# A change to a kernel

A Trainium2 kernel in Tile for eight cores. Each change is traced through the code before it is run; then its result is given, and at the end why.

## The inputs

From the reference program:

~~~python
kernel_name = 'mk_vit_tower_d1_tok_img1024_r4_4554fd'
~~~

The reference program's inputs, by name, type and shape, before any split over the cores:

~~~text
x: bfloat16 [16, 5, 128, 128]
L0_tok_W: bfloat16 [320, 256]
L0_tok_gamma: bfloat16 [256]
L0_attn_Wq: bfloat16 [256, 1024]
L0_attn_Wk: bfloat16 [256, 1024]
L0_attn_Wv: bfloat16 [256, 1024]
L0_attn_Wg: bfloat16 [256, 1024]
L0_attn_Wa: bfloat16 [256, 16]
L0_attn_ba: bfloat16 [16]
L0_attn_Wo: bfloat16 [1024, 256]
L0_attn_gn_w: bfloat16 [1024]
L0_attn_gn_b: bfloat16 [1024]
L0_ffn_w_router: bfloat16 [256, 8]
L0_ffn_w1: bfloat16 [8, 256, 1024]
L0_ffn_b1: bfloat16 [8, 1024]
L0_ffn_w2: bfloat16 [8, 1024, 256]
L0_ffn_b2: bfloat16 [8, 256]
~~~

## The kernel

This version passes the check below.

~~~python
import ml_dtypes
import numpy as np
from concourse import bass, mybir
AF = mybir.ActivationFunctionType
ALU = mybir.AluOpType
BF = mybir.dt.bfloat16
F32 = mybir.dt.float32
C = 112
def input_shard_spec():
    return {"x": (("core_a", "core_b", "hbm"), None, None, None)}
def kernel(tc, ins, outs):
    nc = tc.nc
    full = lambda a: a[tuple(slice(None) for _ in a.shape)]
    ins = {k: full(a) for k, a in ins.items()}
    out = full(outs[0])
    x = ins["x"]
    ii = np.arange(128)
    ident_np = np.eye(128, dtype=np.float32)
    bones_np = np.kron(np.eye(2, dtype=np.float32), np.full((64, 64), 1.0 / 128, np.float32))
    icol_np = (1 + ii[:, None]).astype(np.float32)
    mask_np = np.where(ii[:, None] > ii[None, :], np.float32(-1e30), np.float32(0.0))
    tri_np = (ii[:, None] <= ii[None, :]).astype(np.float32)
    iota_np = np.broadcast_to(1 + ii[None, :], (128, 128)).astype(np.float32)
    cf_d = nc.inline_tensor(np.concatenate([ident_np, bones_np, icol_np, np.kron(np.eye(16), np.ones((8, 1)))], axis=1).astype(np.float32), name="cst_f")
    cb_d = nc.inline_tensor(
        np.concatenate([ident_np, mask_np, mask_np, tri_np, iota_np, np.ones((128, 128), np.float32)], axis=1).astype(ml_dtypes.bfloat16),
        name="cst_b",
    )
    with (
        tc.manual_schedule(engines={mybir.EngineType.PE, mybir.EngineType.Activation, mybir.EngineType.DVE, mybir.EngineType.Pool, mybir.EngineType.SP}),
        tc.sbuf_pool(name="const", bufs=1) as cp,
        tc.sbuf_pool(name="wts", bufs=1) as wp,
        tc.sbuf_pool(name="act", bufs=1) as ap,
        tc.sbuf_pool(name="work", bufs=3) as wk,
        tc.tile_pool(name="dram", bufs=2, space=bass.MemoryType.DRAM) as dp,
        tc.psum_pool(name="psA", bufs=3) as psA,
        tc.psum_pool(name="psB", bufs=2) as psB,
        tc.psum_pool(name="psC", bufs=1) as psC,
    ):
        xt = ap.tile([80, 2, 2048], BF, name="xt", tag="th")
        wt = wp.tile([80, 4, 256], BF, name="wt")
        cb = cp.tile([128, 768], BF, name="cb")
        cf = cp.tile([128, 273], F32, name="cf")
        gam = cp.tile([128, 256], BF, name="gam")
        warm = cp.tile([128, 512], BF, name="warm")
        nc.vector.memset(warm[:], 0.0)
        engs = [nc.sync, nc.scalar]
        wsrc = ins["L0_tok_W"].rearrange("(ci j) d -> ci j d", j=8)
        def load_x(b, c, g, eng):
            src = x[b, c].rearrange("(hp i) w -> i hp w", i=8)
            dst = xt[g * 40 + c * 8 : g * 40 + c * 8 + 8, b].rearrange("p (hp w) -> p hp w", w=128)
            eng.dma_start(out=dst[:, :, 0 : 128 - g], in_=src[:, :, g:128])
        nc.gpsimd.dma_start(out=gam[:], in_=ins["L0_tok_gamma"].unsqueeze(0).to_broadcast([128, 256]))
        for g in range(2):
            nc.gpsimd.dma_start(out=wt[g * 40 : g * 40 + 40], in_=wsrc[:, g::2, :])
        for b in range(2):
            for c in range(5):
                for g in range(2):
                    load_x(b, c, g, nc.gpsimd if b == 1 and c == 4 else (nc.sync, nc.scalar)[g])
        nc.scalar.dma_start(out=cb[:], in_=cb_d[:, :])
        wa = wp.tile([128, 2, 32], BF, name="wa")
        nc.vector.memset(wa[:], 0.0)
        nc.sync.dma_start(out=wa[:, :, 0:16], in_=ins["L0_attn_Wa"].rearrange("(k p) n -> p k n", p=128))
        ba_p = cp.tile([1, 32], BF, name="ba_p")
        nc.vector.memset(ba_p[:], 0.0)
        nc.sync.dma_start(out=ba_p[:, 0:16], in_=ins["L0_attn_ba"].unsqueeze(0))
        nc.scalar.dma_start(out=cf[:], in_=cf_d[:, :])
        vec = cp.tile([80, 128], BF, name="vec")
        nc.scalar.dma_start(out=vec[0:64, :], in_=ins["L0_ffn_b1"].rearrange("e (m p) -> (e m) p", p=128))
        nc.scalar.dma_start(out=vec[64:72, :], in_=ins["L0_attn_gn_w"].rearrange("(m p) -> m p", p=128))
        nc.scalar.dma_start(out=vec[72:80, :], in_=ins["L0_attn_gn_b"].rearrange("(m p) -> m p", p=128))
        wr_b = cp.tile([128, 2, 8], BF, name="wr_b")
        nc.scalar.dma_start(out=wr_b[:], in_=ins["L0_ffn_w_router"].rearrange("(k p) n -> p k n", p=128))
        b2_b = cp.tile([8, 256], BF, name="b2_b")
        nc.scalar.dma_start(out=b2_b[:], in_=ins["L0_ffn_b2"][:, :])
        wq = {}
        for nm in ("Wq", "Wk", "Wv", "Wg"):
            wq[nm] = wp.tile([128, 2, 1024], BF, name="w_" + nm)
            nc.sync.dma_start(out=wq[nm][:], in_=ins["L0_attn_" + nm].rearrange("(k p) n -> p k n", p=128))
        wo = wp.tile([128, 8, 256], BF, name="wo")
        w1 = wp.tile([128, 8, 2, 1024], BF, name="w1")
        w2 = wp.tile([128, 8, 8, 256], BF, name="w2")
        def load_late():
            nc.sync.dma_start(out=wo[:], in_=ins["L0_attn_Wo"].rearrange("(m p) n -> p m n", p=128))
            for e in range(8):
                nc.sync.dma_start(out=w1[:, e], in_=ins["L0_ffn_w1"][e].rearrange("(k p) n -> p k n", p=128))
                nc.sync.dma_start(out=w2[:, e], in_=ins["L0_ffn_w2"][e].rearrange("(m p) n -> p m n", p=128))
        identf, bones, icol, hmask = cf[:, 0:128], cf[:, 128:256], cf[:, 256:257], cf[:, 257:273]
        identb, maskb, tri = cb[:, 0:128], cb[:, 128:384].rearrange("p (a c) -> p a c", a=2), cb[:, 384:512]
        iota, onesb = cb[:, 512 : 512 + C], cb[:, 640:768]
        nhalf = cp.tile([128, 8], F32, name="nhalf")
        nc.gpsimd.memset(nhalf[:], -0.5)
        LR = ap.tile([128, 2, 2, 256], BF, name="LR")
        pc6 = ap.tile([64, 8, 2, 256], BF, name="pc6", tag="oT")
        nc.vector.memset(pc6[:, 0:6], 1.0)
        nc.vector.memset(pc6[:, 6:8], 0.0)
        ones = cp.tile([64, 256], F32, name="ones")
        nc.vector.memset(ones[:], 1.0)
        gnw = cp.tile([128, 2, 8], F32, name="gnw")
        b1f = cp.tile([128, 8, 8], F32, name="b1f")
        wrf = cp.tile([128, 2, 8], F32, name="wrf")
        def prep_vec():
            vps = psA.tile([128, 80], BF, name="vps", tag="ps")
            nc.tensor.transpose(vps[:], vec[:], identb[0:80, 0:80])
            nc.vector.tensor_copy(b1f[:].rearrange("p e m -> p (e m)"), vps[:, 0:64])
            nc.vector.tensor_scalar_mul(gnw[:].rearrange("p a m -> p (a m)"), vps[:, 64:80], 0.5)
        h = ap.tile([128, 4, 256], F32, name="h")
        xnT = ap.tile([128, 2, 512], BF, name="xnT")
        qk = ap.tile([128, 8, 2, 512], BF, name="qk")
        v = ap.tile([128, 4, 1024], BF, name="v")
        th = ap.tile([128, 8, 512], BF, name="th")
        oT = ap.tile([128, 8, 512], BF, name="oT", tag="oT")
        D = [ap.tile([128, 16, 384], BF, name=f"D{b}") for b in range(2)]
        def rstd(dst, var):
            nc.gpsimd.tensor_tensor(dst, var, nhalf[:, 0:1], ALU.pow)
        def center_router():
            cps = psA.tile([128, 8], F32, name="cps", tag="ps")
            for k in range(2):
                nc.tensor.matmul(cps[:], onesb, wr_b[:, k, :], start=(k == 0), stop=(k == 1))
            for k in range(2):
                nc.vector.scalar_tensor_tensor(wrf[:, k, :], cps[:], -1.0 / 256, wr_b[:, k, :], ALU.mult, ALU.add)
        def warm_pe(n):
            wps = psC.tile([128, 512], F32, name="wmp", tag="acc")
            for _ in range(n):
                nc.tensor.matmul(wps[:], warm[:, 0:128], warm[:], start=True, stop=True)
        emb = {}
        def embed_mm(b):
            e2_ps = psB.tile([128, 2, 512], F32, name="e_ps", tag="psb")
            for i in range(2):
                for s in range(4):
                    nc.tensor.matmul(e2_ps[:, i, 0:256], xt[:, b, i * 1024 + 2 * s : i * 1024 + 2 * s + 1017 : 8], wt[:, s, :], start=(s == 0), stop=(s == 3))
            emb[b] = e2_ps
        def embed_st(b):
            st = wk.tile([128, 2, 6], F32, name="st", bufs=2)
            for i in range(2):
                nc.vector.bn_stats(st[:, i], emb[b][:, i, 0:256])
            emb[b] = emb[b], st
        def embed_front(b):
            e2_ps, st = emb[b]
            mv = wk.tile([128, 2, 2], F32, name="mv", bufs=2)
            ve = wk.tile([128, 2], F32, name="ve", bufs=2)
            us = []
            for i in range(2):
                nc.vector.bn_aggr(mv[:, i], st[:, i])
            for i in range(2):
                u = wk.tile([128, 256], F32, name="u", tag="u", bufs=4)
                us.append(u)
                nc.vector.scalar_tensor_tensor(u[:], e2_ps[:, i, 0:256], mv[:, i, 0:1], gam[:], ALU.subtract, ALU.mult)
            nc.vector.tensor_scalar_add(ve[:], mv[:, :, 1], 1e-5)
            st2 = wk.tile([128, 2, 6], F32, name="st2", bufs=2)
            mv2 = wk.tile([128, 2, 2], F32, name="mv2", bufs=2)
            w_ = wk.tile([128, 2], F32, name="w_", bufs=2)
            for i in range(2):
                nc.vector.bn_stats(st2[:, i], us[i][:])
            for i in range(2):
                nc.vector.bn_aggr(mv2[:, i], st2[:, i])
            nc.vector.scalar_tensor_tensor(w_[:], ve[:], 1e-5, mv2[:, :, 1], ALU.mult, ALU.add)
            r1 = wk.tile([128, 2], F32, name="r1", bufs=2)
            s2 = wk.tile([128, 2], F32, name="s2", bufs=2)
            nc.gpsimd.tensor_tensor(s2[:], w_[:], nhalf[:, 0:2], ALU.pow)
            nc.gpsimd.tensor_tensor(r1[:], ve[:], nhalf[:, 0:2], ALU.pow)
            emb[b] = us, mv2, s2, r1
        def embed_back(b):
            us, mv2, s2, r1 = emb[b]
            xns = []
            for i in range(2):
                xn = wk.tile([128, 256], BF, name="xn")
                xns.append(xn)
                nc.vector.tensor_scalar(xn[:], us[i][:], mv2[:, i, 0:1], s2[:, i : i + 1], ALU.subtract, ALU.mult)
            x_ps = psA.tile([128, 2, 2, 128], BF, name="x_ps", tag="ps")
            for i in range(2):
                for k in range(2):
                    nc.tensor.transpose(x_ps[:, k, i, :], xns[i][:, k * 128 : k * 128 + 128], identb)
            (nc.scalar.copy if b == 0 else nc.vector.tensor_copy)(xnT[:, :, b * 256 : b * 256 + 256], x_ps[:].rearrange("p k i c -> p k (i c)"))
            for i in range(2):
                nc.gpsimd.tensor_scalar_mul(h[:, 2 * b + i, :], us[i][:], r1[:, i : i + 1])
        def decay_prep():
            a_ps = psA.tile([64, 256], F32, name="a_ps", tag="ps")
            for b in range(2):
                for k in range(2):
                    nc.tensor.matmul(a_ps[32 * b : 32 * b + 32, :], wa[:, k, :], xnT[:, k, b * 256 : b * 256 + 256], start=(k == 0), stop=False)
                nc.tensor.matmul(a_ps[32 * b : 32 * b + 32, :], ba_p[:], cb[0:1, 640:768].unsqueeze(1).to_broadcast([1, 2, 128]), start=False, stop=True)
            sp = wk.tile([64, 256], F32, name="sp", bufs=1)
            nc.scalar.activation(sp[:], a_ps[:], AF.Softplus)
            return sp
        def decay_chain(sp):
            cum = wk.tile([64, 256], F32, name="cum", bufs=1)
            nc.vector.tensor_tensor_scan(cum[:], ones[:], sp[:], 0.0, ALU.mult, ALU.add)
            res = wk.tile([64, 256], F32, name="res", bufs=1)
            nc.vector.tensor_copy(pc6[:, 0, 0], cum[:])
            nc.vector.tensor_tensor(res[:], cum[:], pc6[:, 0, 0], ALU.subtract)
            nc.vector.tensor_copy(pc6[:, 1, 0], res[:])
            nc.vector.tensor_tensor(res[:], res[:], pc6[:, 1, 0], ALU.subtract)
            nc.vector.tensor_copy(pc6[:, 2, 0], res[:])
            nc.vector.tensor_scalar_mul(pc6[:, 3:6, 1], pc6[:, 0:3, 0], -1.0)
            scr = dp.tile([2, 16, 8, 2, 256], BF, name="scr")
            for b in range(2):
                nc.sync.dma_start(out=scr[b], in_=pc6[32 * b : 32 * b + 16])
                nc.sync.dma_start(out=LR[:, b].rearrange("p l x -> p (l x)"), in_=scr[b].rearrange("h k l x -> (h k) (l x)"))
        Lh = {}
        def l_build(b, i, eng):
            Lh[b, i] = wk.tile([128, 2, 256], BF, name="Lh", bufs=6)
            for j in range(2):
                eng.tensor_scalar_mul(Lh[b, i][:, j, :], LR[:, b, 0, :], hmask[:, 2 * i + j : 2 * i + j + 1])
        def qk_mm(b, mp):
            bs = slice(b * 256, b * 256 + 256)
            p = psB.tile([128, 2, 512], F32, name="qk_ps", tag="psb")
            for j in range(2):
                m = 2 * mp + j
                for i, nm in enumerate(("Wq", "Wk")):
                    for k in range(2):
                        nc.tensor.matmul(p[:, j, i * 256 : i * 256 + 256], wq[nm][:, k, m * 128 : m * 128 + 128], xnT[:, k, bs], start=(k == 0), stop=(k == 1))
            nc.scalar.activation(qk[:, 2 * mp : 2 * mp + 2, :, bs], p[:].rearrange("p j (i x) -> p j i x", i=2), AF.Silu)
        def v_mm(t, hf, eng=None):
            p = psA.tile([128, 512], F32, name="v_ps", tag="ps")
            for k in range(2):
                nc.tensor.matmul(p[:], xnT[:, k, t * 128 : t * 128 + 128], wq["Wv"][:, k, hf * 512 : hf * 512 + 512], start=(k == 0), stop=(k == 1))
            (nc.scalar.copy if eng else nc.vector.tensor_copy)(v[:, t, hf * 512 : hf * 512 + 512], p[:])
        def g_mm(b, m):
            bs = slice(b * 256, b * 256 + 256)
            p = psA.tile([128, 512], F32, name="g_ps", tag="ps")
            for k in range(2):
                nc.tensor.matmul(p[:, 0:256], wq["Wg"][:, k, m * 128 : m * 128 + 128], xnT[:, k, bs], start=(k == 0), stop=(k == 1))
            nc.scalar.activation(th[:, m, bs], p[:, 0:256], AF.Tanh, scale=0.5)
            if b == 0:
                nc.gpsimd.tensor_scalar_add(th[:, m, bs], th[:, m, bs], 1.0)
        def d_pair(b, i):
            dps = [psA.tile([128, 512], F32, name="dps", tag="ps") for _ in range(2)]
            for j in range(2):
                dg = dps[j][:].rearrange("p (a c) -> p a c", c=256)[:, :, 0:128]
                Lt, Rt = Lh[b, i][:, j], LR[:, b, 1]
                nc.tensor.matmul(dg, identb, maskb, start=True, stop=False, skip_group_check=True)
                nc.tensor.matmul(dps[j][:, 0:256], Lt[:, 0:128], Rt[:, 0:256], start=False, stop=False, skip_group_check=True)
                nc.tensor.matmul(dps[j][:, 256:384], Lt[:, 128:256], Rt[:, 128:256], start=False, stop=True, skip_group_check=True)
            for j in range(2):
                nc.scalar.activation(D[b][:, 2 * i + j, :], dps[j][:, 0:384], AF.Exp)
        ost = {}
        As = {}
        def att_s0(b, m):
            bs = slice(b * 256, b * 256 + 256)
            if m == 0:
                ost[b] = wk.tile([128, 8, 6], F32, name="ost", bufs=2)
            sps = psB.tile([128, 2, 512], F32, name="sps", tag="psb")
            for hh in range(2):
                ps_ = slice(64 * hh, 64 * hh + 64)
                q_ = qk[ps_, m, 0, bs]
                k_ = qk[ps_, m, 1, bs]
                nc.tensor.matmul(sps[:, hh, 0:256], k_[:, 0:128], q_, start=True, stop=True)
                nc.tensor.matmul(sps[:, hh, 256:384], k_[:, 128:256], q_[:, 128:256], start=True, stop=True)
            As[b, m] = sps
        def att_s(b, m):
            att_s0(b, m)
            att_a(b, m)
        def att_a(b, m):
            sps = As[b, m]
            A = As[b, m] = wk.tile([128, 2, 384], BF, name="A")
            nc.vector.tensor_tensor(A[:], sps[:, :, 0:384], D[b][:, 2 * m : 2 * m + 2, :], ALU.mult)
        def att_o(b, m):
            bs = slice(b * 256, b * 256 + 256)
            A = As[b, m]
            ops = (psC if b == 0 else psA).tile([128, 512], F32, name="ops", tag="acc" if b == 0 else "ps")
            for hh in range(2):
                hd = 2 * m + hh
                po = slice(64 * hh, 64 * hh + 64)
                nc.tensor.matmul(ops[po, 0:256], v[:, 2 * b, hd * 64 : hd * 64 + 64], A[:, hh, 0:256], start=True, stop=False, skip_group_check=True)
                nc.tensor.matmul(ops[po, 128:256], v[:, 2 * b + 1, hd * 64 : hd * 64 + 64], A[:, hh, 256:384], start=False, stop=True, skip_group_check=True)
            nc.scalar.copy(oT[:, m, bs], ops[:, 0:256])
            nc.vector.bn_stats(ost[b][:, m, :], oT[:, m, bs])
        gn_st = {}
        def gn_a(b, g):
            bs = slice(b * 256, b * 256 + 256)
            ms = slice(4 * g, 4 * g + 4)
            o3 = ost[b][:, ms].rearrange("p m (e s) -> p e m s", s=3)
            Y = wk.tile([128, 2, 4, 2], F32, name="Y", bufs=2)
            nc.vector.tensor_copy(Y[:, :, :, 0], o3[:, :, :, 1])
            msq = wk.tile([128, 2, 4], F32, name="msq", bufs=2)
            nc.vector.tensor_tensor(msq[:], o3[:, :, :, 1], o3[:, :, :, 1], ALU.mult)
            nc.vector.scalar_tensor_tensor(Y[:, :, :, 1], o3[:, :, :, 2], 1.0 / 128, msq[:], ALU.mult, ALU.add)
            gn_st[b, g] = Y
        def gn_b(b, g):
            Y = gn_st[b, g]
            gps = psA.tile([128, 4, 2], F32, name="gps", tag="ps")
            for e in range(2):
                nc.tensor.matmul(gps[:].rearrange("p m s -> p (m s)"), bones, Y[:, e].rearrange("p m s -> p (m s)"), start=(e == 0), stop=(e == 1))
            gm = wk.tile([128, 4, 2], F32, name="gm", bufs=2)
            nc.vector.tensor_copy(gm[:], gps[:])
            gv = wk.tile([128, 4], F32, name="gv", bufs=2)
            nc.vector.tensor_tensor(gv[:], gm[:, :, 0], gm[:, :, 0], ALU.mult)
            nc.vector.scalar_tensor_tensor(gv[:], gm[:, :, 1], 1e-5, gv[:], ALU.add, ALU.subtract)
            gr = wk.tile([128, 4], F32, name="gr", bufs=2)
            nc.gpsimd.tensor_tensor(gr[:], gv[:], nhalf[:, 0:4], ALU.pow)
            gn_st[b, g] = gm, gr
        def gn_c(b, g):
            bs = slice(b * 256, b * 256 + 256)
            ms = slice(4 * g, 4 * g + 4)
            gm, gr = gn_st[b, g]
            gs = wk.tile([128, 4], F32, name="gs", bufs=2)
            nc.vector.tensor_tensor(gs[:], gr[:], gnw[:, 0, ms], ALU.mult)
            gb = wk.tile([128, 4], F32, name="gb", bufs=2)
            nc.vector.tensor_tensor(gb[:], gm[:, :, 0], gs[:], ALU.mult)
            nc.vector.tensor_tensor(gb[:], gnw[:, 1, ms], gb[:], ALU.subtract)
            ons = []
            for i in range(5):
                if i < 4:
                    on = wk.tile([128, 256], BF, name="on")
                    ons.append(on)
                    nc.vector.tensor_scalar(on[:], oT[:, 4 * g + i, bs], gs[:, i : i + 1], gb[:, i : i + 1], ALU.mult, ALU.add)
                if i:
                    m = 4 * g + i - 1
                    if b == 0:
                        nc.vector.tensor_tensor(oT[:, m, bs], th[:, m, bs], ons[i - 1][:], ALU.mult)
                    else:
                        nc.vector.scalar_tensor_tensor(oT[:, m, bs], th[:, m, bs], 1.0, ons[i - 1][:], ALU.add, ALU.mult)
        x2 = ap.tile([128, 4, 256], BF, name="x2")
        wgt = ap.tile([128, 4, 8], BF, name="wgt")
        sel = ap.tile([128, 4, 8], BF, name="sel")
        pm = ap.tile([128, 4, 8], F32, name="pm")
        pmb = ap.tile([128, 4, 8], BF, name="pmb")
        rt = {}
        def router_wo(b, g):
            if g == 0:
                rt[b] = psB.tile([128, 2, 512], F32, name="wo_ps", tag="psb")
            p = rt[b]
            for i in range(2):
                t = 2 * b + i
                for m in range(4 * g, 4 * g + 4):
                    nc.tensor.matmul(p[:, i, 0:256], oT[:, m, t * 128 : t * 128 + 128], wo[:, m, :], start=(m == 0), stop=(m == 7))
        rr = {}
        def r_a(b):
            p = rt[b]
            st = wk.tile([128, 2, 6], F32, name="st", bufs=2)
            xp = psA.tile([128, 2, 2, 128], F32, name="xp", tag="ps")
            for i in range(2):
                t = 2 * b + i
                nc.vector.tensor_tensor(h[:, t, :], p[:, i, 0:256], h[:, t, :], ALU.add)
            for i in range(2):
                for k in range(2):
                    nc.tensor.transpose(xp[:, i, k, :], h[:, 2 * b + i, k * 128 : k * 128 + 128], identf)
            for i in range(2):
                nc.vector.bn_stats(st[:, i], h[:, 2 * b + i, :])
            rr[b] = st, xp
        def r_b(b):
            st, xp = rr[b]
            mv = wk.tile([128, 2, 2], F32, name="mv", bufs=2)
            ve = wk.tile([128, 2], F32, name="ve", bufs=2)
            xTf = wk.tile([128, 2, 2, 128], F32, name="xTf", bufs=1)
            nc.vector.tensor_copy(xTf[:], xp[:])
            lp = psA.tile([128, 2, 8], F32, name="lp", tag="ps")
            for i in range(2):
                for k in range(2):
                    nc.tensor.matmul(lp[:, i], xTf[:, i, k, :], wrf[:, k, :], start=(k == 0), stop=(k == 1))
            for i in range(2):
                nc.vector.bn_aggr(mv[:, i], st[:, i])
            nc.vector.tensor_scalar_add(ve[:], mv[:, :, 1], 1e-5)
            r1 = wk.tile([128, 2], F32, name="r1", bufs=2)
            nc.gpsimd.tensor_tensor(r1[:], ve[:], nhalf[:, 0:2], ALU.pow)
            rr[b] = mv, r1, lp
        def r_c(b):
            mv, r1, lp = rr[b]
            ts = slice(2 * b, 2 * b + 2)
            lg = wk.tile([128, 2, 8], F32, name="lg", bufs=1)
            nc.vector.tensor_copy(lg[:], lp[:])
            mx = wk.tile([128, 2, 8], F32, name="mx", bufs=1)
            for i in range(2):
                nc.vector.max(mx[:, i], lg[:, i])
            nmr = wk.tile([128, 2], F32, name="nmr", bufs=1)
            nc.vector.scalar_tensor_tensor(nmr[:], mv[:, :, 0], -1.0, r1[:], ALU.mult, ALU.mult)
            nc.scalar.activation(x2[:, 2 * b, :], h[:, 2 * b, :], AF.Identity, bias=nmr[:, 0:1], scale=r1[:, 0:1])
            nc.gpsimd.tensor_scalar(x2[:, 2 * b + 1, :], h[:, 2 * b + 1, :], mv[:, 1, 0:1], r1[:, 1:2], ALU.subtract, ALU.mult)
            dd = wk.tile([128, 2, 8], F32, name="dd", bufs=1)
            nc.vector.tensor_tensor(dd[:], lg[:], mx[:, :, 0:1].to_broadcast([128, 2, 8]), ALU.subtract)
            nc.vector.memset(mx[:, :, 2:8], 3e38)
            rep = wk.tile([128, 2, 8], F32, name="rep", bufs=1)
            for i in range(2):
                nc.vector.match_replace(rep[:, i], mx[:, i], lg[:, i], 3.2e38)
            nc.vector.tensor_tensor(sel[:, ts, :], rep[:], lg[:], ALU.not_equal)
            nc.vector.tensor_tensor(dd[:], dd[:], r1[:].unsqueeze(2).to_broadcast([128, 2, 8]), ALU.mult)
            tt = wk.tile([128, 2, 8], F32, name="tt", bufs=1)
            nc.scalar.activation(tt[:], dd[:], AF.Tanh, scale=0.5)
            rt[b] = tt
        def r_d(b):
            ts = slice(2 * b, 2 * b + 2)
            pp = psA.tile([128, 2, 8], F32, name="pp", tag="ps")
            nc.tensor.matmul(pp[:, 0], tri, sel[:, 2 * b, :], start=True, stop=True)
            nc.tensor.matmul(pp[:, 1], tri, sel[:, 2 * b + 1, :], start=True, stop=False)
            nc.tensor.matmul(pp[:, 1], onesb, sel[:, 2 * b, :], start=False, stop=True)
            nc.vector.tensor_tensor(pm[:, ts, :], pp[:], sel[:, ts, :], ALU.mult)
            P[b] = ap.tile([128, 2, 8, C], BF, name="P", tag=f"D{b}")
            ex_p(b, 0, nc.vector)
            for e in range(1, 8):
                ex_p(b, e, nc.vector if e == 1 else nc.gpsimd)
            nc.vector.tensor_copy(pmb[:, ts, :], pm[:, ts, :])
        def router_weights(b):
            ts = slice(2 * b, 2 * b + 2)
            tt = rt[b]
            dn = wk.tile([128, 2, 8], F32, name="dn", bufs=1)
            nc.vector.tensor_scalar(dn[:], tt[:], -1.0, 1.0, ALU.mult, ALU.add)
            nc.vector.reciprocal(dn[:], dn[:])
            ex = wk.tile([128, 2, 8], F32, name="ex", bufs=1)
            se = wk.tile([128, 2], F32, name="se", bufs=1)
            nc.vector.scalar_tensor_tensor(ex[:], tt[:], 1.0, dn[:], ALU.add, ALU.mult)
            nc.vector.tensor_reduce(se[:], ex[:], mybir.AxisListType.X, ALU.add)
            nc.vector.reciprocal(se[:], se[:])
            nc.vector.tensor_tensor(ex[:], ex[:], sel[:, ts, :], ALU.mult)
            nc.vector.tensor_tensor(wgt[:, ts, :], ex[:], se[:].unsqueeze(2).to_broadcast([128, 2, 8]), ALU.mult)
        P, PT, acc, wsl = {}, {}, {}, {}
        def dispatch(b):
            acc[b] = psC.tile([128, 512], F32, name="acc", tag="acc")[:].rearrange("p (t d) -> p t d", t=2)
            wps = psA.tile([8, 2, 128], BF, name="wps", tag="ps")
            for tt in range(2):
                nc.tensor.transpose(wps[:, tt], wgt[:, 2 * b + tt, :], identb)
            wT = wk.tile([8, 2, 128], BF, name="wT", bufs=2)
            nc.vector.tensor_copy(wT[:], wps[:])
            for tt in range(2):
                nc.tensor.matmul(acc[b][:, tt], wT[:, tt], b2_b[:], start=(tt == 0), stop=False, skip_group_check=True)
        def ex_p(b, e, eng):
            for tt in range(2):
                t = 2 * b + tt
                eng.tensor_scalar(P[b][:, tt, e, :], iota, pm[:, t, e : e + 1], None, ALU.is_equal)
        xg, hT = {}, {}
        def ex_pt(b, e2):
            pb = psA.tile([C, 2, 256], F32, name="pb", tag="ps")
            for j in range(2):
                for tt in range(2):
                    lw = pmb[:, 2 * b + tt, 2 * e2 + j : 2 * e2 + j + 1].to_broadcast([128, C])
                    nc.tensor.matmul(pb[:, j, tt * 128 : tt * 128 + 128], lw, identb, start=True, stop=True)
            PT[b, e2] = wk.tile([C, 2, 256], BF, name="PT", bufs=2)
            nc.vector.tensor_scalar(PT[b, e2][:], pb[:], icol[0:C], None, ALU.is_equal)
        def ex_gather(b, e):
            gp = psA.tile([128, 2, C], F32, name="gp", tag="ps")
            for k in range(2):
                for tt in range(2):
                    nc.tensor.matmul(gp[:, k], x2[:, 2 * b + tt, k * 128 : k * 128 + 128], P[b][:, tt, e, :], start=(tt == 0), stop=(tt == 1))
            xg[b, e] = wk.tile([128, 2, C], BF, name="xg")
            (nc.scalar.copy if b == 0 else nc.vector.tensor_copy)(xg[b, e][:], gp[:])
        def ex_w1(b, e):
            hp = psB.tile([128, 2, 512], F32, name="hp", tag="psb")
            hT[b, e] = wk.tile([128, 8, C], BF, name="hT")
            for m in range(8):
                for k in range(2):
                    nc.tensor.matmul(hp[:, m // 4, (m % 4) * C : (m % 4) * C + C], w1[:, e, k, m * 128 : m * 128 + 128], xg[b, e][:, k], start=(k == 0), stop=(k == 1))
            for m in range(8):
                nc.scalar.activation(hT[b, e][:, m, :], hp[:, m // 4, (m % 4) * C : (m % 4) * C + C], AF.Gelu_apprx_tanh, bias=b1f[:, e, m : m + 1])
        ys = {}
        def ex_w2(b, e):
            yp = psA.tile([C, 512], F32, name="yp", tag="ps")
            for m in range(8):
                nc.tensor.matmul(yp[:, 0:256], hT[b, e][:, m, :], w2[:, e, m, :], start=(m == 0), stop=(m == 7))
            for tt in range(2):
                nc.tensor.matmul(yp[:, 256:257], P[b][:, tt, e, :], wgt[:, 2 * b + tt, e : e + 1], start=(tt == 0), stop=(tt == 1))
            ys[b, e] = wk.tile([C, 256], BF, name="y")
            nc.vector.tensor_scalar(ys[b, e][:], yp[:, 0:256], yp[:, 256:257], None, ALU.mult)
        def ex_scatter(b, e):
            for tt in range(2):
                nc.tensor.matmul(acc[b][:, tt], PT[b, e // 2][:, e % 2, tt * 128 : tt * 128 + 128], ys[b, e][:], start=False, stop=(e == 7), skip_group_check=True)
        def expert_step(b, i, hook=lambda n: None):
            if i < 8:
                if i == 0 and b == 1:
                    ex_gather(b, 0)
                if i < 7 and (b, i) != (0, 0):
                    ex_gather(b, i + 1)
                ex_w1(b, i)
                hook(1)
                if i == 0:
                    router_weights(b)
                if i % 2 == 0:
                    ex_pt(b, i // 2)
            if i == 1:
                dispatch(b)
            if i >= 2:
                ex_scatter(b, i - 2)
            hook(1)
            if 1 <= i <= 8:
                ex_w2(b, i - 1)
            hook(1)
        ov = out.rearrange("b s d -> (b s) d").rearrange("(r t p) d -> p r t d", r=8, p=128)
        def finish(b):
            mine = ap.tile([128, 2, 256], BF, name=f"mine{b}")
            nc.vector.tensor_tensor(mine[:], acc[b], h[:, 2 * b : 2 * b + 2, :], ALU.add)
            every = ap.tile([128, 8, 512], BF, name=f"every{b}", tag="qk" if b == 0 else "v")
            with tc.collective(replica_groups=[list(range(8))], shared_outs=[every[:]], sems=1) as cc:
                (recv,) = cc.sems
                cc.remote_dma_broadcast_einops(every[:], mine[:].rearrange("p t d -> p (t d)"), remote_sem=recv, repeat="R p f -> S p R f")
                cc.wait_inc(recv, 16, acquire=[every[:]])
            ev = every[:].rearrange("p r (t d) -> p r t d", t=2)
            for tt in range(2):
                nc.sync.dma_start(out=ov[:, :, 2 * b + tt], in_=ev[:, :, tt])
        warm_pe(11)
        embed_mm(0)
        embed_st(0)
        warm_pe(5)
        embed_mm(1)
        embed_front(0)
        embed_st(1)
        warm_pe(4)
        embed_back(0)
        embed_front(1)
        warm_pe(2)
        qk_mm(0, 0)
        qk_mm(0, 1)
        embed_back(1)
        sp = decay_prep()
        for hf in range(2):
            v_mm(0, hf)
        qk_mm(0, 2)
        qk_mm(0, 3)
        decay_chain(sp)
        load_late()
        for hf in range(2):
            v_mm(1, hf)
        for m in range(4):
            qk_mm(1, m)
        center_router()
        prep_vec()
        for m in range(2):
            g_mm(0, m)
        for hf in range(2):
            v_mm(2, hf)
        for i in range(4):
            l_build(0, i, nc.vector)
        for i in range(10):
            if i < 8:
                if i < 6:
                    g_mm(0, i + 2)
                d_pair(0, i)
            if i < 4:
                l_build(0, i + 4, nc.vector)
            elif i < 8:
                l_build(1, i - 4, nc.vector)
            if i == 0:
                v_mm(3, 0)
            if i == 7:
                gn_b(0, 0)
            if 1 <= i < 9:
                att_s(0, i - 1)
            if i == 8:
                gn_c(0, 0)
            if i >= 2:
                att_o(0, i - 2)
            if i == 5:
                gn_a(0, 0)
        gn_a(0, 1)
        d_pair(1, 0)
        v_mm(3, 1, 1)
        att_s0(1, 0)
        gn_b(0, 1)
        att_a(1, 0)
        for i in range(4, 8):
            l_build(1, i, nc.vector) if i < 6 else None
        router_wo(0, 0)
        d_pair(1, 1)
        g_mm(1, 0)
        gn_c(0, 1)
        d_pair(1, 2)
        g_mm(1, 1)
        att_s0(1, 1)
        router_wo(0, 1)
        att_a(1, 1)
        d_pair(1, 3)
        r_a(0)
        g_mm(1, 2)
        g_mm(1, 3)
        r_b(0)
        d_pair(1, 4)
        r_c(0)
        l_build(1, 6, nc.vector)
        l_build(1, 7, nc.vector)
        att_o(1, 0)
        d_pair(1, 5)
        g_mm(1, 4)
        r_d(0)
        att_s0(1, 2)
        att_o(1, 1)
        d_pair(1, 6)
        g_mm(1, 5)
        ex_gather(0, 0)
        ex_gather(0, 1)
        att_a(1, 2)
        d_pair(1, 7)
        g_mm(1, 6)
        g_mm(1, 7)
        att_s(1, 3)
        att_o(1, 2)
        so = [("s", 4), ("o", 3), ("s", 5), ("o", 4), ("s", 6), ("o", 5), ("s", 7), ("o", 6), ("o", 7)]
        def att_next(n):
            for _ in range(n):
                if so:
                    k_, m_ = so.pop(0)
                    (att_s if k_ == "s" else att_o)(1, m_)
        for i in range(8):
            expert_step(0, i, att_next)
            if i == 0:
                gn_a(1, 0)
            if i == 1:
                gn_b(1, 0)
            if i == 2:
                gn_c(1, 0)
            if i == 3:
                gn_a(1, 1)
                router_wo(1, 0)
            if i == 4:
                gn_b(1, 1)
                gn_c(1, 1)
            if i == 5:
                router_wo(1, 1)
                r_a(1)
            if i == 6:
                r_b(1)
                r_c(1)
        r_d(1)
        expert_step(0, 8)
        expert_step(1, 0)
        expert_step(0, 9)
        finish(0)
        for i in range(1, 10):
            expert_step(1, i)
        finish(1)
~~~

## The check

Each version is built for the chip and then run in the instruction-level simulator with its race detector on. The run must end, and the outputs must be finite and agree with the reference within bounds. A version can fail by a data race, a semaphore race, a deadlock, NaN or inf, wrong values, a read of memory that it has not written, or a refusal by the build. The simulator fills memory that was never written with NaN and refuses most reads of bytes that still belong to an earlier tile. Tile gives a tile its slot at its first write; tiles of one tag take their slots in the order in which the code first writes them, while other ready work may be reordered; a deadlock over slots is found when the kernel is built.

## Change 1, to the kernel above

~~~diff
--- before.py
+++ after.py
@@ -5,6 +5,7 @@
 ALU = mybir.AluOpType
 BF = mybir.dt.bfloat16
 F32 = mybir.dt.float32
+OVE = (mybir.EngineType.PE, mybir.EngineType.Activation, mybir.EngineType.DVE)
 C = 112
 def input_shard_spec():
     return {"x": (("core_a", "core_b", "hbm"), None, None, None)}
@@ -385,11 +386,13 @@
             nc.tensor.matmul(pp[:, 1], tri, sel[:, 2 * b + 1, :], start=True, stop=False)
             nc.tensor.matmul(pp[:, 1], onesb, sel[:, 2 * b, :], start=False, stop=True)
             nc.vector.tensor_tensor(pm[:, ts, :], pp[:], sel[:, ts, :], ALU.mult)
+            rr[b] = pp
             P[b] = ap.tile([128, 2, 8, C], BF, name="P", tag=f"D{b}")
             ex_p(b, 0, nc.vector)
             for e in range(1, 8):
                 ex_p(b, e, nc.vector if e == 1 else nc.gpsimd)
             nc.vector.tensor_copy(pmb[:, ts, :], pm[:, ts, :])
+            count(b)
         def router_weights(b):
             ts = slice(2 * b, 2 * b + 2)
             tt = rt[b]
@@ -404,6 +407,35 @@
             nc.vector.tensor_tensor(ex[:], ex[:], sel[:, ts, :], ALU.mult)
             nc.vector.tensor_tensor(wgt[:, ts, :], ex[:], se[:].unsqueeze(2).to_broadcast([128, 2, 8]), ALU.mult)
         P, PT, acc, wsl = {}, {}, {}, {}
+        cmax = cp.tile([128, 2], F32, name="cmax")
+        flag = cp.tile([128, 1], mybir.dt.int32, name="flag")
+        def count(b):
+            nc.vector.tensor_reduce(cmax[:, b : b + 1], rr[b][:, 1], mybir.AxisListType.X, ALU.max)
+            if b == 1:
+                nc.vector.tensor_scalar(flag[:], cmax[:, 0:1], cmax[:, 1:2], float(C), ALU.max, ALU.is_gt)
+        def overflow():
+            fv = nc.values_load(flag[127:128, 0:1], engines=OVE, min_val=0, max_val=1)
+            with tc.If(fv > 0):
+                xT2 = ap.tile([128, 2, 512], BF, name="xT2", tag="oT")
+                for t in range(4):
+                    xps = psA.tile([128, 2, 128], BF, name="xps", tag="ps")
+                    for k in range(2):
+                        nc.tensor.transpose(xps[:, k], x2[:, t, k * 128 : k * 128 + 128], identb)
+                    nc.vector.tensor_copy(xT2[:, :, t * 128 : t * 128 + 128], xps[:])
+                wov = wk.tile([128, 4, 8], F32, name="wov", bufs=1)
+                nc.vector.scalar_tensor_tensor(wov[:], pm[:], float(C), wgt[:], ALU.is_gt, ALU.mult)
+                hD = ap.tile([128, 8, 512], BF, name="hD", tag="th")
+                for e in range(8):
+                    for m in range(8):
+                        hps = psA.tile([128, 512], F32, name="hps", tag="ps")
+                        for k in range(2):
+                            nc.tensor.matmul(hps[:], w1[:, e, k, m * 128 : m * 128 + 128], xT2[:, k, :], start=(k == 0), stop=(k == 1))
+                        nc.scalar.activation(hD[:, m, :], hps[:], AF.Gelu_apprx_tanh, bias=b1f[:, e, m : m + 1])
+                    for t in range(4):
+                        yps = psA.tile([128, 256], F32, name="yps", tag="ps")
+                        for m in range(8):
+                            nc.tensor.matmul(yps[:], hD[:, m, t * 128 : t * 128 + 128], w2[:, e, m, :], start=(m == 0), stop=(m == 7))
+                        nc.vector.scalar_tensor_tensor(h[:, t, :], yps[:], wov[:, t, e : e + 1], h[:, t, :], ALU.mult, ALU.add)
         def dispatch(b):
             acc[b] = psC.tile([128, 512], F32, name="acc", tag="acc")[:].rearrange("p (t d) -> p t d", t=2)
             wps = psA.tile([8, 2, 128], BF, name="wps", tag="ps")
@@ -476,7 +508,10 @@
         ov = out.rearrange("b s d -> (b s) d").rearrange("(r t p) d -> p r t d", r=8, p=128)
         def finish(b):
             mine = ap.tile([128, 2, 256], BF, name=f"mine{b}")
-            nc.vector.tensor_tensor(mine[:], acc[b], h[:, 2 * b : 2 * b + 2, :], ALU.add)
+            if b == 0:
+                nc.gpsimd.tensor_copy(mine[:], h[:, 0:2, :])
+            else:
+                nc.vector.tensor_tensor(mine[:], acc[b], h[:, 2 * b : 2 * b + 2, :], ALU.add)
             every = ap.tile([128, 8, 512], BF, name=f"every{b}", tag="qk" if b == 0 else "v")
             with tc.collective(replica_groups=[list(range(8))], shared_outs=[every[:]], sems=1) as cc:
                 (recv,) = cc.sems
@@ -611,7 +646,10 @@
         expert_step(0, 8)
         expert_step(1, 0)
         expert_step(0, 9)
-        finish(0)
+        nc.vector.tensor_tensor(h[:, 0:2, :], acc[0], h[:, 0:2, :], ALU.add)
         for i in range(1, 10):
             expert_step(1, i)
+            if i == 3:
+                overflow()
+                finish(0)
         finish(1)
~~~

### Trace

1. The hunks in order.
 - `OVE` names three engines: PE, Activation and DVE.
 - `r_d` stores `rr[b] = pp` (a psA bank, tag "ps") and calls `count(b)` at its end.
 - New tiles are `cmax` [128,2] F32 and `flag` [128,1] int32 in pool "const".
 - `count` writes `cmax` and `flag` on DVE.
 - `overflow` loads `flag` into registers and opens `tc.If`. Inside are `xT2` (tag "oT"), `hD` (tag "th"), `wov`, psA tiles `xps`, `hps`, `yps`, and in-place updates of `h`.
 - `finish(0)` copies `h[:, 0:2]` on Pool; `finish(1)` keeps the sum.
 - The main program adds `acc[0]` into `h` where `finish(0)` stood, and runs `overflow()` then `finish(0)` after `expert_step(1, 3)`.

2. Does `rr[b]` still hold `pp` when `count` reads it? `r_c(b)` unpacks `rr[b]` before `r_d(b)` rebinds it. `r_a(1)` binds `rr[1]` at i=5, long after `count(0)`, and touches only key 1. `count(1)` runs inside `r_d(1)`. Each read gets its own `pp`.

3. Does holding `pp` longer block the "ps" slots? The DVE order in `r_d` is `pm`, `ex_p` for e=0 and 1, `pmb`, then the reduce. None needs a later psA tile. `P[b]` needs `D[b]` free. For b=0 its last reader is `att_a(0, 7)`, before `r_d(0)`. For b=1 it is the `("s", 7)` entry. Three entries of `so` go per step, nine in all, so the list is empty after i=2 and `r_d(1)` comes later. The next "ps" user waits slightly longer, with no cycle.

4. What number does `cmax` hold? `pp[:, 1]` is `tri` on the second tile plus `onesb` on the first. At partition 127 `tri` covers all 128 rows, so the row holds each expert's full count over 256 tokens. The maximum over eight experts is the fullest expert. `flag` computes max(cmax0, cmax1) and then `> 112`, giving 0 or 1, and row 127 is the row loaded. `cmax[:, 0:1]` is written by `count(0)` before `count(1)` reads it, and the load follows `r_d(1)`. The bounds 0 and 1 fit.

5. Operand legality. The reduce reads one PSUM tensor along the free axis and writes SBUF. The `flag` instruction has an SBUF input, a [128,1] F32 pointer scalar and an immediate. `wov` reads `pm` and `wgt`, both SBUF from partition 0. The `h` update inside the branch has one PSUM tensor, one SBUF tensor and a pointer scalar in SBUF; the Trainium skill's PSUM page allows one PSUM tensor input per VectorE instruction. The Pool copy touches only `h` and `mine`, both SBUF, so the rule that GpSimd has no PSUM path is kept. That rule also fits why `acc[0]` is added on DVE first.

6. Shapes inside the branch. `xps` is [128,2,128] BF, matching `xT2[:, :, t*128 : t*128+128]`. `hps` is 512 F32, exactly one 2 KiB bank. `hD` is 8×512 bf16 = 8192 bytes, the same as `th`. `xT2` takes 2048 bytes of the 8192 in tag "oT". PSUM remains 3 + 2×2 + 1 = 8 banks. SBUF growth is `wov` (128 bytes), `cmax` and `flag`; small.

7. Can tags "oT" and "th" be taken at that point? `oT`'s last readers are the matmuls of `router_wo(1, 1)` at i=5 of the first expert loop. `th`'s last reader is `gn_c(1, 1)` at i=4. Both precede `overflow()`, and no later line names `oT` or `th`. So neither slot waits on an instruction behind the branch.

8. Does the branch need a "ps" slot held by something behind it? `expert_step(1, 3)` issues `ex_gather(1, 4)`, `ex_w1(1, 3)`, `ex_scatter(1, 1)` and `ex_w2(1, 2)`. The `gp` and `yp` tiles are read on DVE in the same step. At the branch every psA tile has had its last reader issued. Inside, `xps` is consumed by a copy, `hps` by an activation, `yps` by a DVE update, each before the third successor. `hp` is in psB and `acc[1]` in psC, which the branch leaves alone. No slot cycle shows.

9. Are the branch's inputs written? `x2[:, 2:4]` comes from `r_c(1)`, `pm[:, 2:4]` from `r_d(1)`, and `wgt[:, 2:4]` from `router_weights(1)` in `expert_step(1, 0)`. `w1`, `w2` and `b1f` are loaded and used before. All four token tiles are covered.

10. Is the result right when the branch is skipped? `h[:, 0:2]` already holds `h + acc[0]` in F32, and Pool casts it to bf16: the same sum and final rounding as before. `h[:, 2:4]` is unchanged until `finish(1)` adds `acc[1]`. When taken, the term is `wov = (pm > 112) * wgt`, exactly the tokens whose position no `iota` column 1..112 matches. `b2` is already in `acc` through `wT`. Each token is counted once either way.

11. Is `acc[0]` read before `acc[1]` takes the one psC bank? The new add follows `expert_step(0, 9)`, whose `ex_scatter(0, 7)` is the last writer. `dispatch(1)` is in `expert_step(1, 1)`, after it. The dependence on the bank is tracked both ways.

12. Can cores diverge and hang the collective? `finish(0)` stands outside the branch, so every core issues it whichever way its own flag goes. The branch body uses only PE, Activation and DVE, exactly the engines that load the value; it contains no DMA and no Pool work. `every0` takes "qk", whose last reads were the scores of batch 1. `mine0` on Pool depends on `h`, written by DVE in or before the branch, and Tile makes that wait. How increments of a skipped body are balanced is not in the printed lines; Tile schedules an `If` as one unit and generates its semaphores.

13. Weighing: the riskiest new access is the Pool read of `h[:, 0:2, :]` after a conditional DVE writer. It is closed by the wait that Tile makes for the tracked accesses to `h`, with `overflow()` before `finish(0)` in the code. The remaining doubt is the builder's handling of `values_load` and `tc.If` under the manual schedule, which no line contradicts. The forecast is that the version passes.

Verdict before the run: it passes the check (chance of passing: 75 in 100).

### Result

The version passed the check.

## Why change 1 passed

A near version deadlocked:

~~~text
concourse.bass_interp.DeadlockException: Deadlock detected!
Tile acc_1802 (needed by I-1808, InstMatmult from kernel.py::447) is waiting for a slot of tag 'acc' (without tag= or offset=, a tile's tag is its name) of pool 'psC' (bufs=1); all of that tag's slots are held by acc_1193.
If the tiles on a line above must be live at the same time, raise bufs= for their tag or give some of them another tag.
Core 0, ins I-1809, InstMatmult from kernel.py::447 deadlocked waiting for instruction I-1808, InstMatmult from kernel.py::447 to start in instruction I-1809
[cut]
~~~

From that version to this one:

~~~diff
--- before.py
+++ after.py
@@ -509,5 +509,8 @@
         def finish(b):
             mine = ap.tile([128, 2, 256], BF, name=f"mine{b}")
-            nc.vector.tensor_tensor(mine[:], acc[b], h[:, 2 * b : 2 * b + 2, :], ALU.add)
+            if b == 0:
+                nc.gpsimd.tensor_copy(mine[:], h[:, 0:2, :])
+            else:
+                nc.vector.tensor_tensor(mine[:], acc[b], h[:, 2 * b : 2 * b + 2, :], ALU.add)
             every = ap.tile([128, 8, 512], BF, name=f"every{b}", tag="qk" if b == 0 else "v")
             with tc.collective(replica_groups=[list(range(8))], shared_outs=[every[:]], sems=1) as cc:
@@ -644,4 +647,5 @@
         expert_step(1, 0)
         expert_step(0, 9)
+        nc.vector.tensor_tensor(h[:, 0:2, :], acc[0], h[:, 0:2, :], ALU.add)
         for i in range(1, 10):
             expert_step(1, i)
~~~

The place that could most easily break is the single psC slot. Tag "acc" has bufs=1, and `dispatch(1)`, called in `expert_step(1, 1)`, needs that slot for the second `acc` tile. `finish(0)` now stands after `expert_step(1, 3)`. If it still read `acc[0]` there, the first tile could not be released before the second asks for the slot, while the read is issued behind it.

The line `nc.vector.tensor_tensor(h[:, 0:2, :], acc[0], h[:, 0:2, :], ALU.add)`, placed right after `expert_step(0, 9)`, is the last read of `acc[0]`. It comes before the loop, so the slot is free when `dispatch(1)` writes. `finish(0)` then copies only `h[:, 0:2, :]`, in SBUF, which Pool may read.

The near version lacks that line and keeps `acc[b]` in `finish`. Its message says the same: `acc_1802` waits for a slot of tag 'acc' of 'psC', held by `acc_1193`. The tie to these hunks is direct. The rule, at bufs=1 one slot per tag until the last access in program order, comes from the code and the message. The overflow sum also stays right, because the branch adds to `h` before the copy.

On a chip. No chip run of this version is shown, and a pass in the simulator leaves that open.

The trace in hindsight. The forecast was right. Step 11 decided it: the new add reads `acc[0]` before `dispatch(1)` takes the one psC slot. Step 13 ranked the Pool read of `h` as riskiest, though the slot was the tighter place.

The count in step 3 holds: `att_next` pops one entry per `hook(1)` call, and a step calls it three times, so the nine entries of `so` go in i=0 to 2.

Step 12 left the padding of a skipped body to unseen lines; the pass settles that for the arm the inputs take. Whether the arm was entered is not shown, so its body may be not run.

To carry over. When a consumer of a PSUM accumulator is moved later past the next tile of the same single-slot tag, check that the accumulator's last read still precedes that tile's first write.
